# A change to a kernel

A Trainium2 kernel in Tile for eight cores. Each change is traced through the code before it is run; then its result is given, and at the end why.

## The inputs

From the reference program:

~~~python
kernel_name = 'mk_prb_d1_jaxref_r8_a4035f'
~~~

The reference program's inputs, by name, type and shape, before any split over the cores:

~~~text
L0_attn_hidden_states: bfloat16 [16, 256, 128]
L0_attn_Wq: bfloat16 [128, 128]
L0_attn_bq: bfloat16 [128]
L0_attn_Wk: bfloat16 [128, 128]
L0_attn_bk: bfloat16 [128]
L0_attn_Wv: bfloat16 [128, 128]
L0_attn_bv: bfloat16 [128]
L0_ffn_norm1_w: bfloat16 [128]
L0_ffn_norm2_w: bfloat16 [128]
L0_ffn_Wq: bfloat16 [128, 128]
L0_ffn_Wdkv: bfloat16 [64, 128]
L0_ffn_Wuk: bfloat16 [128, 64]
L0_ffn_Wuv: bfloat16 [128, 64]
L0_ffn_Wo: bfloat16 [128, 128]
L0_ffn_ln_g: bfloat16 [64]
L0_ffn_ln_b: bfloat16 [64]
L0_ffn_gate_w: bfloat16 [4, 128]
L0_ffn_gate_b: bfloat16 [4]
L0_ffn_W1: bfloat16 [4, 512, 128]
L0_ffn_b1: bfloat16 [4, 512]
L0_ffn_W2: bfloat16 [4, 128, 512]
L0_ffn_b2: bfloat16 [4, 128]
~~~

## The kernel

This version passes the check below.

~~~python
import ml_dtypes
import numpy as np
from concourse import bass, mybir
from concourse.libnrt import (
    CoreAddress,
    get_dma_mask_from_physical,
    logical_to_physical_core_id,
)
F32 = mybir.dt.float32
BF16 = mybir.dt.bfloat16
ACT = mybir.ActivationFunctionType
ALU = mybir.AluOpType
AX = mybir.AxisListType
ENG = mybir.EngineType
SAFE = 70.0
def input_shard_spec():
    return {"L0_attn_hidden_states": (("core_a", "core_b", "hbm"), None, None)}
def _consts():
    p = np.arange(128)
    ident = np.eye(128)
    rot = np.zeros((128, 128))
    for h in range(16):
        for d in range(4):
            rot[8 * h + d + 4, 8 * h + d] = -1.0
            rot[8 * h + d, 8 * h + d + 4] = 1.0
    jm = np.zeros((128, 4))
    jm[p, (p // 8) % 4] = 1.0
    ho = np.zeros((128, 16))
    ho[p, p // 8] = 1.0
    a = np.concatenate([ident, rot, jm, ho, np.ones((128, 1))], axis=1)
    freq = 1.0 / 10000.0 ** ((p % 4) / 4.0)
    ang = freq[:, None] * np.arange(256)[None, :]
    avg = np.zeros((128, 128))
    avg[p, p // 2] = 0.25
    row0 = np.zeros((128, 128))
    row0[0] = 1.0
    b = np.concatenate([np.cos(ang), np.sin(ang), avg, row0], axis=1)
    key = np.arange(256)[None, None, :]
    qry = 2 * p[:, None, None] + np.arange(2)[None, :, None]
    c = np.where(key <= qry, 0.0, -1e30).reshape(128, 512)
    return [t.astype(ml_dtypes.bfloat16) for t in (a, b, c)]
def kernel(tc, ins, outs):
    nc = tc.nc
    I = {k.replace("L0_", ""): v for k, v in ins.items()}
    out = outs[0]
    x_in = I["attn_hidden_states"]
    ca_np, cb_np, cc_np = _consts()
    ca_d = nc.inline_tensor(ca_np)
    cb_d = nc.inline_tensor(cb_np)
    cc_d = nc.inline_tensor(cc_np)
    v, s, g_, t_ = nc.vector, nc.scalar, nc.gpsimd, nc.tensor
    with (
        tc.sbuf_pool(name="sb", bufs=1) as sb,
        tc.psum_pool(name="psS", bufs=2) as psS,
        tc.psum_pool(name="psO", bufs=1) as psO,
        tc.psum_pool(name="psA", bufs=3) as psA,
    ):
        def T(shape, dt, name):
            return sb.tile(shape, dt, name=name)
        def R(shape, dt, name, bufs=2):
            return sb.tile(shape, dt, name=name, tag=name, bufs=bufs)
        def PA(shape, dt=F32):
            return psA.tile(shape, dt, name="pa", tag="pa")
        def PO(shape=(128, 2, 16, 9)):
            return psO.tile(list(shape), F32, name="po", tag="po")
        def PSS(shape, dt=F32):
            return psS.tile(shape, dt, name="S", tag="S")
        x = T([128, 4, 128], BF16, "x")
        nc.sync.dma_start(
            out=x[:].rearrange("p (b a) d -> p b (a d)", a=2), in_=x_in.rearrange("b (p a) d -> p b (a d)", a=2)
        )
        ca = T([128, ca_np.shape[1]], BF16, "ca")
        s.dma_start(out=ca[:], in_=ca_d[:, :])
        ident, IR = ca[:, 0:128], ca[:, 0:256]
        jmask, hones, one1 = ca[:, 256:260], ca[:, 260:276], ca[:, 276:277]
        cols = T([128, 4], BF16, "cols")
        def column(eng, k, nm, n=128):
            eng.dma_start(out=cols[0:n, k : k + 1], in_=I[nm].rearrange("(p o) -> p o", o=1))
        column(nc.sync, 0, "ffn_norm1_w")
        wdkv = T([64, 128], BF16, "wdkv")
        nc.sync.dma_start(out=wdkv[:], in_=I["ffn_Wdkv"][:, :])
        wq_f = T([128, 128], BF16, "wq_f")
        s.dma_start(out=wq_f[:], in_=I["ffn_Wq"][:, :])
        mhalf = T([128, 4], F32, "mhalf")
        v.memset(mhalf[:], -0.5)
        warm = T([128, 1], F32, "warm")
        s.activation(warm[:], mhalf[:, 0:1], ACT.Exp)
        cb = T([128, cb_np.shape[1]], BF16, "cb")
        nc.sync.dma_start(out=cb[:], in_=cb_d[:, :])
        cs = cb[:, 0:512].rearrange("p (a t) -> p a t", a=2)
        avg, row0 = cb[:, 512:640], cb[:, 640:768]
        column(g_, 2, "ffn_ln_g", 64)
        column(g_, 3, "ffn_ln_b", 64)
        wukv = T([128, 2, 64], BF16, "wukv")
        nc.sync.dma_start(out=wukv[:, 0, :], in_=I["ffn_Wuk"][:, :])
        nc.sync.dma_start(out=wukv[:, 1, :], in_=I["ffn_Wuv"][:, :])
        wqkv = T([128, 384], BF16, "wqkv")
        brow = T([128, 384], BF16, "brow")
        v.memset(brow[:], 0.0)
        for k, c in enumerate("qkv"):
            nc.sync.dma_start(out=wqkv[:, 128 * k : 128 * k + 128], in_=I["attn_W" + c][:, :])
        for k, c in enumerate("qkv"):
            nc.sync.dma_start(out=brow[0:1, 128 * k : 128 * k + 128], in_=I["attn_b" + c].rearrange("(o p) -> o p", o=1))
        gw = T([4, 128], BF16, "gw")
        nc.sync.dma_start(out=gw[:], in_=I["ffn_gate_w"][:, :])
        column(nc.sync, 1, "ffn_norm2_w")
        wo = T([128, 128], BF16, "wo")
        nc.sync.dma_start(out=wo[:], in_=I["ffn_Wo"][:, :])
        w1T = T([128, 4, 512], BF16, "w1T")
        nc.sync.dma_start_transpose(out=w1T[:].rearrange("p e h -> p (e h)").unsqueeze(1), in_=I["ffn_W1"].rearrange("e h d -> (e h) d"))
        w2T = T([128, 4, 512], BF16, "w2T")
        nc.sync.dma_start_transpose(out=w2T[:], in_=I["ffn_W2"].rearrange("e d h -> (e d) h"))
        gb = T([128, 4], BF16, "gb")
        nc.sync.dma_start(out=gb[:], in_=I["ffn_gate_b"].rearrange("(o p) -> o p", o=1).to_broadcast([128, 4]))
        n2b = T([128, 128], BF16, "n2b")
        nc.sync.dma_start(out=n2b[:], in_=I["ffn_norm2_w"].rearrange("(o p) -> o p", o=1).to_broadcast([128, 128]))
        b1 = T([128, 512], BF16, "b1")
        v.memset(b1[:], 0.0)
        nc.sync.dma_start(out=b1[0:4, :], in_=I["ffn_b1"][:, :])
        b2 = T([128, 128], BF16, "b2")
        v.memset(b2[:], 0.0)
        nc.sync.dma_start(out=b2[0:4, :], in_=I["ffn_b2"][:, :])
        cm = T([128, 2, 256], BF16, "cm")
        nc.sync.dma_start(out=cm[:].rearrange("p a c -> p (a c)"), in_=cc_d[:, :])
        tie = T([128, 2, 4], F32, "tie")
        for e in range(4):
            v.memset(tie[:, :, e], 4.0 - e)
        vx = T([128, 4, 16, 9], BF16, "vx")
        g_.memset(vx[:], 1.0)
        oh16 = T([128, 2, 2, 128], BF16, "oh16")
        v.memset(oh16[:], 0.0)
        ones = T([128, 128], BF16, "ones")
        v.memset(ones[:], 1.0)
        P1z = [T([128, 2, 4, 256], BF16, f"P1z{n}") for n in range(4)]
        for n in range(4):
            if n < 2:
                v.memset(P1z[n][:, :, :, 0:128], 0.0)
        bad = T([128, 1], BF16, "bad")
        v.memset(bad[:], 0.0)
        colf = T([128, 4], F32, "colf")
        xn16 = T([128, 4, 128], BF16, "xn16")
        h116 = T([128, 4, 128], BF16, "h116")
        nmr = T([128, 4], F32, "nmr")
        hT = T([128, 512], BF16, "hT")
        xT = T([128, 512], BF16, "xT")
        xrT = T([128, 512], BF16, "xrT")
        mv = T([128, 4, 2], F32, "mv")
        ve = T([128, 2, 4], F32, "ve")
        rr = T([128, 2, 4], F32, "rr")
        rstd, rh = rr[:, 0, :], rr[:, 1, :]
        def ln_stats(b):
            s2 = slice(2 * b, 2 * b + 2)
            sts = []
            for i in (2 * b, 2 * b + 1):
                sts.append(R([128, 6], F32, "st", 4))
                v.bn_stats(sts[-1][:], x[:, i, :])
            for k, i in enumerate((2 * b, 2 * b + 1)):
                v.bn_aggr(mv[:, i, :], sts[k][:])
            v.tensor_scalar(ve[:, 1, s2], mv[:, s2, 1], 1.0 + 1e-6, 1e-11, ALU.mult, ALU.add)
            g_.tensor_tensor(rh[:, s2], ve[:, 1, s2], mhalf[:, 0:2], ALU.pow)
        def ln_rstd():
            v.tensor_scalar(ve[:, 0, :], mv[:, :, 1], 1e-5, None, ALU.add)
            g_.tensor_tensor(rstd, ve[:, 0, :], mhalf[:], ALU.pow)
        def ln_h(b):
            pt = PA([128, 256], BF16)
            for k, i in enumerate((2 * b, 2 * b + 1)):
                v.tensor_scalar(h116[:, i, :], x[:, i, :], mv[:, i, 0:1], rh[:, i : i + 1], ALU.subtract, ALU.mult)
                t_.transpose(pt[:, 128 * k : 128 * k + 128], h116[:, i, :], ident)
            dst = hT[:, 256 * b : 256 * b + 256].rearrange("p (c a) -> p a c", a=2)
            src = pt[:].rearrange("p (a c) -> p a c", a=2)
            s.copy(dst, src)
        wqT = T([128, 256], BF16, "wqT")
        wdT = T([128, 64], BF16, "wdT")
        wkvT = T([64, 384], BF16, "wkvT")
        def mla_weights_q():
            p = PA([128, 64])
            t_.matmul(p[:], wdkv[:], ident[0:64, 0:64], start=True, stop=True)
            s.activation(wdT[:], p[:], ACT.Copy, scale=colf[:, 0:1])
            p = PA([128, 256])
            t_.matmul(p[:], wq_f[:], IR, start=True, stop=True)
            s.activation(wqT[:], p[:], ACT.Copy, scale=colf[:, 0:1])
        def mla_weights_kv():
            p = PA([64, 384])
            t_.matmul(p[:, 0:256], wukv[:, 0, :], IR, start=True, stop=True)
            t_.matmul(p[:, 256:384], wukv[:, 1, :], ident, start=True, stop=True)
            s.copy(wkvT[:], p[:])
        qT = T([128, 4, 512], BF16, "qT")
        qra = T([128, 512], BF16, "qra")
        kT = T([128, 512], BF16, "kT")
        latT = T([64, 512], BF16, "latT")
        lat = T([128, 4, 64], BF16, "lat")
        mvl = T([128, 4, 2], F32, "mvl")
        rl = T([128, 4], F32, "rl")
        jmf = T([128, 4], F32, "jmf")
        pzs, pqs, pts, pvs, pks, pxs = {}, {}, {}, {}, {}, {}
        def mla_z(b):
            s2 = slice(2 * b, 2 * b + 2)
            pz = pzs[b] = PO([128, 2, 64]) if b == 0 else PSS([128, 2, 64])
            for k in range(2):
                i = 2 * b + k
                t_.matmul(pz[:, k, :], hT[:, 128 * i : 128 * i + 128], wdT[:], start=True, stop=True)
        def mla_zstats(b):
            s2 = slice(2 * b, 2 * b + 2)
            pz = pzs[b]
            sts = [R([128, 6], F32, "st", 4) for k in range(2)]
            for k in range(2):
                v.bn_stats(sts[k][:], pz[:, k, :])
            for k in range(2):
                v.bn_aggr(mvl[:, 2 * b + k, :], sts[k][:])
            tm2 = R([128, 2], F32, "tm2")
            v.tensor_scalar(tm2[:], mvl[:, s2, 1], 1e-5, None, ALU.add)
            g_.tensor_tensor(rl[:, s2], tm2[:], mhalf[:, 0:2], ALU.pow)
        def mla_q(b):
            sl = slice(256 * b, 256 * b + 256)
            pq = PSS([128, 2, 256])
            for k in range(2):
                t_.matmul(pq[:, k, :], wqT[:, 128 * k : 128 * k + 128], hT[:, sl], start=True, stop=True)
            pqs[b] = pq
        def mla_qrope(b):
            sl = slice(256 * b, 256 * b + 256)
            qc = R([128, 2, 256], BF16, "qc")
            v.tensor_tensor(qc[:], pqs[b][:], cs, ALU.mult)
            v.tensor_tensor(qra[:, sl], qc[:, 0, :], qc[:, 1, :], ALU.add)
        def mla_qmask(b):
            sl = slice(256 * b, 256 * b + 256)
            for j in range(4):
                v.tensor_scalar(qT[:, j, sl], qra[:, sl], jmask[:, j : j + 1], None, ALU.mult)
        def mla_lat(b):
            sl = slice(256 * b, 256 * b + 256)
            pt = PA([64, 2, 128], BF16)
            for k in range(2):
                i = 2 * b + k
                v.tensor_scalar(lat[:, i, :], pzs[b][:, k, :], mvl[:, i, 0:1], rl[:, i : i + 1], ALU.subtract, ALU.mult)
                t_.transpose(pt[:, k, :], lat[:, i, :], ident)
            pts[b] = pt
        def mla_latT(b):
            sl = slice(256 * b, 256 * b + 256)
            pt = pts[b]
            s.activation(latT[:, sl], pt[:].rearrange("p a c -> p (a c)"), ACT.Identity, bias=colf[0:64, 3:4], scale=colf[0:64, 2:3])
        def mla_kv(b):
            s2 = slice(2 * b, 2 * b + 2)
            sl = slice(256 * b, 256 * b + 256)
            pk = PA([128, 2, 256])
            for k in range(2):
                t_.matmul(pk[:, k, :], wkvT[:, 128 * k : 128 * k + 128], latT[:, sl], start=True, stop=True)
            pv = PA([128, 2, 128])
            for k in range(2):
                i = 2 * b + k
                t_.matmul(pv[:, k, :], latT[:, 128 * i : 128 * i + 128], wkvT[:, 256:384], start=True, stop=True)
            pks[b], pvs[b] = pk, pv
        def mla_krope(b):
            sl = slice(256 * b, 256 * b + 256)
            kc = R([128, 2, 256], BF16, "qc")
            v.tensor_tensor(kc[:], pks[b][:], cs, ALU.mult)
            v.tensor_tensor(kT[:, sl], kc[:, 0, :], kc[:, 1, :], ALU.add)
        def mla_v(b):
            s2 = slice(2 * b, 2 * b + 2)
            pv = pvs[b]
            s.copy(
                vx[:, s2, :, 0:8].rearrange("p a h d -> p (a h) d"),
                pv[:].rearrange("p a (h d) -> p (a h) d", d=8),
            )
        sqk = T([128, 2, 512], BF16, "sqk")
        mqk = T([16, 2], F32, "mqk")
        flag = T([1, 1], mybir.dt.int32, "flag")
        def bound_square(n):
            src = (qra, kT)[n]
            g_.tensor_tensor(sqk[:, n, :], src[:], src[:], ALU.mult)
        def bound_max(n):
            p = PA([16, 512])
            t_.matmul(p[:], hones, sqk[:, n, :], start=True, stop=True)
            v.tensor_reduce(mqk[:, n : n + 1], p[:], AX.X, ALU.max)
        def bound_flag():
            ok = T([16, 1], F32, "ok")
            v.tensor_tensor(ok[:], mqk[:, 0:1], mqk[:, 1:2], ALU.mult)
            v.tensor_scalar(ok[:], ok[:], 8.0 * SAFE ** 2, None, ALU.is_lt)
            v.tensor_scalar(bad[0:16, :], ok[:], -1.0, 1.0, ALU.mult, ALU.add)
            p = PA([1, 1])
            t_.matmul(p[:], bad[:], one1, start=True, stop=True)
            v.tensor_copy(flag[:], p[:])
        attn = T([128, 4, 128], BF16, "attn")
        scale = float(8.0 ** -0.5)
        def normalise(b, po):
            rs = R([128, 2, 16], F32, "rs")
            v.reciprocal(rs[:], po[:, :, :, 8])
            v.tensor_tensor(
                attn[:, 2 * b : 2 * b + 2, :].rearrange("p a (h d) -> p (a h) d", d=8),
                po[:, :, :, 0:8].rearrange("p a h d -> p (a h) d"),
                rs[:].rearrange("p a h -> p (a h)").unsqueeze(2).to_broadcast([128, 32, 8]),
                ALU.mult,
            )
        def att_scores(b, n):
            c0 = 256 * b
            gp, r = n % 2, n // 2
            S = PSS([128, 2, 512])
            for gi in range(2):
                g = 2 * gp + gi
                rows = slice(32 * g, 32 * g + 32)
                if r == 0:
                    lhs, rhs = kT[rows, c0 + 128 : c0 + 256], qT[rows, :, c0 + 128 : c0 + 256]
                else:
                    lhs, rhs = kT[rows, c0 : c0 + 128], qT[rows, 2 * r - 2 : 2 * r, c0 : c0 + 256]
                t_.matmul(S[:, gi, :], lhs, rhs, start=True, stop=True, tile_position=(32 * g, 0))
            return S
        masks = []
        def att_exp(b, n, S):
            gp, r = n % 2, n // 2
            if r == 0:
                P = P1z[2 * b + gp][:].rearrange("p g j q -> p (g j) q")[:, :, 128:256]
                s.activation(P, S[:].rearrange("p g (j q) -> p (g j) q", j=4), ACT.Exp, scale=scale)
                masks.append(g_.affine_select(P, P, pattern=[[0, 8], [1, 128]], compare_op=ALU.is_ge, fill=0.0, base=0, channel_multiplier=-1))
                return None
            P = R([128, 4, 256], BF16, "P0", 4)
            s.activation(P[:].rearrange("p j q -> p (j q)"), S[:].rearrange("p g c -> p (g c)"), ACT.Exp, scale=scale)
            g_.affine_select(
                P[:, :, 0:128], P[:, :, 0:128], pattern=[[0, 4], [1, 128]],
                compare_op=ALU.is_ge, fill=0.0, base=0, channel_multiplier=-1,
            )
            return P
        def att_pv(b, n, P, po):
            gp, r = n % 2, n // 2
            for gi in range(2):
                for jj in range(2):
                    j = 2 * r - 2 + jj
                    h = 4 * (2 * gp + gi) + j
                    for k in range(2):
                        t_.matmul(po[:, k, h, :], P1z[2 * b + gp][:, gi, j, k::2], vx[:, 2 * b + 1, h, :], start=True, stop=False)
                        t_.matmul(po[:, k, h, :], P[:, 2 * gi + jj, k::2], vx[:, 2 * b, h, :], start=False, stop=True)
        def attention_max(b):
            po = PO()
            for k in range(2):
                for g in range(4):
                    rows = slice(32 * g, 32 * g + 32)
                    sc = R([128, 4, 256], F32, "sc", 1)
                    for hh in range(2):
                        S = PSS([128, 2, 256])
                        for jj in range(2):
                            t_.matmul(
                                S[:, jj, :], qT[rows, 2 * hh + jj, 256 * b + k : 256 * b + 256 : 2], kT[rows, 256 * b : 256 * b + 256],
                                start=True, stop=True, tile_position=(32 * g, 0),
                            )
                        v.scalar_tensor_tensor(
                            sc[:, 2 * hh : 2 * hh + 2], S[:], scale, cm[:, k, :].unsqueeze(1).to_broadcast([128, 2, 256]), ALU.mult, ALU.add
                        )
                    mx = R([128, 4], F32, "mx", 1)
                    v.tensor_reduce(mx[:], sc[:], AX.X, ALU.max)
                    v.tensor_tensor(sc[:], sc[:], mx[:].unsqueeze(2).to_broadcast([128, 4, 256]), ALU.subtract)
                    pe = R([128, 4, 256], BF16, "pe", 1)
                    s.activation(pe[:], sc[:], ACT.Exp)
                    pp = PA([128, 4, 2, 128], BF16)
                    for j in range(4):
                        for c in range(2):
                            t_.transpose(pp[:, j, c, :], pe[:, j, 128 * c : 128 * c + 128], ident)
                    peT = R([128, 4, 2, 128], BF16, "peT", 1)
                    v.tensor_copy(peT[:], pp[:])
                    for j in range(4):
                        h = 4 * g + j
                        for c in range(2):
                            t_.matmul(po[:, k, h, :], peT[:, j, c, :], vx[:, 2 * b + c, h, :], start=(c == 0), stop=(c == 1))
            normalise(b, po)
        eq = T([128, 4, 128], BF16, "eq")
        kn = T([128, 4, 128], BF16, "kn")
        kv = T([128, 4, 128], BF16, "kv")
        qeT = T([128, 512], BF16, "qeT")
        nmx = T([128, 4, 2], F32, "nmx")
        sm = T([128, 4, 2], F32, "sm")
        rsm = T([128, 4, 2], F32, "rsm")
        base = T([128, 4, 128], F32, "base")
        pls = {}
        def lm_x(b):
            pt = PA([128, 2, 128], BF16)
            for k in range(2):
                i = 2 * b + k
                s.activation(xn16[:, i, :], x[:, i, :], ACT.Identity, bias=nmr[:, i : i + 1], scale=rstd[:, i : i + 1])
                t_.transpose(pt[:, k, :], xn16[:, i, :], ident)
            pxs[b] = pt
        def lm_xT(b):
            pt = pxs[b]
            s.copy(xT[:, 256 * b : 256 * b + 256], pt[:].rearrange("p a c -> p (a c)"))
        def lm_proj(i):
            pl = pls[i] = PA([128, 384])
            t_.matmul(pl[:], xT[:, 128 * i : 128 * i + 128], wqkv[:], start=True, stop=False)
            t_.matmul(pl[:], row0, brow[:], start=False, stop=True)
        def lm_max(i):
            pl = pls[i]
            v.tensor_reduce(nmx[:, i, :], pl[:, 0:256].rearrange("p (a c) -> p a c", a=2), AX.X, ALU.max, negate=True)
        def lm_exp(i):
            pl = pls[i]
            s.activation(eq[:, i, :], pl[:, 0:128], ACT.Exp, bias=nmx[:, i, 0:1], accum_out=sm[:, i, 0:1])
            s.activation(kn[:, i, :], pl[:, 128:256], ACT.Exp, bias=nmx[:, i, 1:2], accum_out=sm[:, i, 1:2])
        def lm_kn(i):
            pl = pls[i]
            v.reciprocal(rsm[:, i, :], sm[:, i, :])
            v.tensor_scalar(kn[:, i, :], kn[:, i, :], rsm[:, i, 1:2], None, ALU.mult)
            v.tensor_tensor(kv[:, i, :], kn[:, i, :], pl[:, 256:384], ALU.mult)
        def landmark_b(b):
            pt = PA([128, 2, 128], BF16)
            for k in range(2):
                t_.transpose(pt[:, k, :], eq[:, 2 * b + k, :], ident)
            v.tensor_copy(qeT[:, 256 * b : 256 * b + 256], pt[:].rearrange("p a c -> p (a c)"))
            pm = PA([128, 128])
            for k in range(2):
                t_.matmul(pm[:], avg, kn[:, 2 * b + k, :], start=(k == 0), stop=(k == 1))
            klm = R([128, 128], BF16, "klm")
            v.tensor_copy(klm[:], pm[:])
            yield
            pmg = PA([128, 2, 128])
            for k in range(2):
                t_.matmul(pmg[:, 1, :], kn[:, 2 * b + k, :], kv[:, 2 * b + k, :], start=(k == 0), stop=(k == 1))
            t_.matmul(pmg[:, 0, :], klm[:], klm[:], start=True, stop=True)
            mg = R([128, 2, 128], BF16, "mg")
            v.tensor_copy(mg[:], pmg[:])
            yield
            pg = PA([128, 128])
            t_.matmul(pg[:], mg[:, 0, :], mg[:, 1, :], start=True, stop=True)
            MG = R([128, 128], BF16, "MG")
            v.tensor_copy(MG[:], pg[:])
            yield
            pl2 = PA([128, 2, 128])
            for k in range(2):
                i = 2 * b + k
                t_.matmul(pl2[:, k, :], qeT[:, 128 * i : 128 * i + 128], MG[:], start=True, stop=True)
            for k in range(2):
                i = 2 * b + k
                v.scalar_tensor_tensor(base[:, i, :], pl2[:, k, :], rsm[:, i, 0:1], x[:, i, :], ALU.mult, ALU.add)
            yield
        woX = T([128, 136], BF16, "woX")
        gwf = T([128, 4], F32, "gwf")
        gw16 = T([128, 8], BF16, "gw16")
        wgf = T([128, 4], F32, "wgf")
        sgw = T([128, 4], F32, "sgw")
        lgx = T([128, 4, 4], F32, "lgx")
        def hi_lo(dst, src):
            v.tensor_copy(dst[:, 0:4], src)
            v.tensor_tensor(dst[:, 4:8], src, dst[:, 0:4], ALU.subtract)
        def gate_weights():
            v.tensor_copy(colf[:, 1:2], cols[:, 1:2])
            p = PA([128, 4])
            t_.matmul(p[:], gw[:], ident[0:4, 0:4], start=True, stop=True)
            v.tensor_scalar(gwf[:], p[:], colf[:, 1:2], None, ALU.mult)
            hi_lo(gw16, gwf[:])
            p = PA([128, 128], BF16)
            t_.transpose(p[:], wo[:], ident)
            v.tensor_copy(woX[:, 0:128], p[:])
            yield
            p = PA([128, 2, 2, 4])
            t_.matmul(p[:, 0].rearrange("p a c -> p (a c)"), wo[:], gw16[:], start=True, stop=True)
            t_.matmul(p[:, 1].rearrange("p a c -> p (a c)"), ones[:], gw16[:], start=True, stop=True)
            pc = R([128, 2, 2, 4], F32, "pc")
            v.tensor_copy(pc[:], p[:])
            v.tensor_tensor(wgf[:], pc[:, 0, 0, :], pc[:, 0, 1, :], ALU.add)
            v.tensor_tensor(sgw[:], pc[:, 1, 0, :], pc[:, 1, 1, :], ALU.add)
            hi_lo(woX[:, 128:136], wgf[:])
            p = PA([128, 4, 128], BF16)
            for i in range(4):
                t_.transpose(p[:, i, :], x[:, i, :], ident)
            v.tensor_copy(xrT[:], p[:].rearrange("p a c -> p (a c)"))
            yield
            p = PA([128, 4, 2, 4])
            for i in range(4):
                t_.matmul(p[:, i].rearrange("p a c -> p (a c)"), xrT[:, 128 * i : 128 * i + 128], gw16[:], start=True, stop=True)
            lt = R([128, 4, 2, 4], F32, "lt")
            v.tensor_copy(lt[:], p[:])
            v.tensor_tensor(lgx[:], lt[:, :, 0, :], lt[:, :, 1, :], ALU.add)
            v.tensor_tensor(
                lt[:, :, 0, :], mv[:, :, 0].unsqueeze(2).to_broadcast([128, 4, 4]),
                sgw[:].unsqueeze(1).to_broadcast([128, 4, 4]), ALU.mult,
            )
            v.tensor_tensor(lgx[:], lgx[:], lt[:, :, 0, :], ALU.subtract)
            v.tensor_tensor(lgx[:], lgx[:], rstd.unsqueeze(2).to_broadcast([128, 4, 4]), ALU.mult)
            yield
        bs2 = T([128, 4, 128], F32, "bs2")
        osb = T([128, 4, 128], BF16, "osb")
        attnT = T([128, 512], BF16, "attnT")
        def tail(b):
            s2 = slice(2 * b, 2 * b + 2)
            pt = PA([128, 2, 128], BF16)
            for k in range(2):
                t_.transpose(pt[:, k, :], attn[:, 2 * b + k, :], ident)
            v.tensor_copy(attnT[:, 256 * b : 256 * b + 256], pt[:].rearrange("p a c -> p (a c)"))
            pw = PA([128, 2, 136]) if b == 0 else PO((128, 2, 136))
            t_.matmul(pw[:, :, 0:128], ident, xn16[:, s2, :], start=True, stop=False)
            yield
            for k in range(2):
                i = 2 * b + k
                t_.matmul(pw[:, k, 0:128], attnT[:, 128 * i : 128 * i + 128], woX[:, 0:128], start=False, stop=False)
                t_.matmul(pw[:, k, 128:136], attnT[:, 128 * i : 128 * i + 128], woX[:, 128:136], start=False, stop=(k == 1))
            ss = R([128, 2], F32, "ss")
            for k in range(2):
                sq = R([128, 128], F32, "sq", 4)
                s.activation(sq[:], pw[:, k, 0:128], ACT.Square, scale=float(128.0 ** -0.5), accum_out=ss[:, k : k + 1])
            lg = R([128, 2, 4], F32, "lg")
            v.tensor_tensor(lg[:], pw[:, :, 128:132], lgx[:, s2, :], ALU.add)
            v.tensor_tensor(lg[:], pw[:, :, 132:136], lg[:], ALU.add)
            yield
            r2 = R([128, 2], F32, "r2")
            v.tensor_scalar(ss[:], ss[:], 1e-6, None, ALU.add)
            g_.tensor_tensor(r2[:], ss[:], mhalf[:, 0:2], ALU.pow)
            yield
            lm = R([128, 2], F32, "lm")
            for k in range(2):
                v.scalar_tensor_tensor(lg[:, k, :], lg[:, k, :], r2[:, k : k + 1], gb[:], ALU.mult, ALU.add)
            x2r = R([128, 2, 128], BF16, "x2r")
            v.tensor_reduce(lm[:], lg[:], AX.X, ALU.max)
            v.scalar_tensor_tensor(x2r[:, 0, :], pw[:, 0, 0:128], r2[:, 0:1], n2b[:], ALU.mult, ALU.mult)
            for k in range(2):
                v.scalar_tensor_tensor(lg[:, k, :], lg[:, k, :], lm[:, k : k + 1], tie[:, k, :], ALU.is_ge, ALU.mult)
            lt = R([128, 2], F32, "lt2")
            v.tensor_reduce(lt[:], lg[:], AX.X, ALU.max)
            v.scalar_tensor_tensor(x2r[:, 1, :], pw[:, 1, 0:128], r2[:, 1:2], n2b[:], ALU.mult, ALU.mult)
            oh = R([128, 2, 4], F32, "oh")
            v.tensor_tensor(oh[:], lg[:], lt[:].unsqueeze(2).to_broadcast([128, 2, 4]), ALU.is_equal)
            v.tensor_tensor(oh16[:, b, :, 0:4], lg[:], lt[:].unsqueeze(2).to_broadcast([128, 2, 4]), ALU.is_equal)
            yield
            xmT = R([128, 4, 2, 128], BF16, "xmT")
            for k in range(2):
                xm = R([128, 4, 128], BF16, "xm", 4)
                pxm = PA([128, 4, 128], BF16)
                for e in range(4):
                    if k == 0 or b == 0:
                        v.tensor_scalar(xm[:, e, :], x2r[:, k, :], oh[:, k, e : e + 1], None, ALU.mult)
                    else:
                        s.activation(xm[:, e, :], x2r[:, k, :], ACT.Copy, scale=oh[:, k, e : e + 1])
                    t_.transpose(pxm[:, e, :], xm[:, e, :], ident)
                v.tensor_copy(xmT[:, :, k, :], pxm[:])
                yield
            po = PA([128, 2, 128], BF16)
            for k in range(2):
                t_.transpose(po[:, k, :], oh16[:, b, k, :], ident)
            ohT = R([128, 256], BF16, "ohT")
            s.copy(ohT[:], po[:].rearrange("p a c -> p (a c)"))
            for k in range(2):
                t_.matmul(pw[:, k, 0:128], ohT[:, 128 * k : 128 * k + 128], b2[:], start=False, stop=True, skip_group_check=True)
            v.tensor_tensor(bs2[:, s2, :], base[:, s2, :], pw[:, :, 0:128], ALU.add)
            yield
            hsb = R([128, 4, 256], BF16, "hsb")
            for j in range(4):
                H = PSS([128, 256])
                for e in range(4):
                    t_.matmul(H[:], w1T[:, e, 128 * j : 128 * j + 128], xmT[:, e].rearrange("p k c -> p (k c)"), start=(e == 0), stop=False)
                t_.matmul(H[:], b1[:, 128 * j : 128 * j + 128], ohT[:], start=False, stop=True)
                if j % 2 == 0:
                    s.activation(hsb[:, j, :], H[:], ACT.Relu)
                else:
                    v.tensor_scalar(hsb[:, j, :], H[:], 0.0, None, ALU.max)
                yield
            for k in range(2):
                i = 2 * b + k
                py = PSS([128, 4, 128])
                for j in range(4):
                    t_.matmul(py[:], hsb[:, j, 128 * k : 128 * k + 128], w2T[:, j], start=(j == 0), stop=(j == 3))
                for e in range(4):
                    dst = bs2[:, i, :] if e < 3 else osb[:, i, :]
                    v.scalar_tensor_tensor(dst, py[:, e, :], oh[:, k, e : e + 1], bs2[:, i, :], ALU.mult, ALU.add)
                yield
        recv = T([128, 8, 4, 128], BF16, "recv")
        ov = out.rearrange("(r b) (p a) d -> r p b (a d)", b=2, a=2)
        def step(gen, n=1):
            for _ in range(n):
                next(gen, None)
        def run(gen):
            for _ in gen:
                pass
        with tc.manual_schedule(engines={ENG.PE, ENG.Activation, ENG.DVE, ENG.Pool}):
            ln_stats(0)
            ln_stats(1)
            v.tensor_copy(colf[:, 0:1], cols[:, 0:1])
            ln_rstd()
            mla_weights_q()
            ln_h(0)
            ln_h(1)
            mla_z(0)
            mla_q(0)
            mla_z(1)
            mla_zstats(0)
            v.scalar_tensor_tensor(nmr[:], mv[:, :, 0], -1.0, rstd, ALU.mult, ALU.mult)
            mla_weights_kv()
            mla_zstats(1)
            for n in (2, 3):
                g_.memset(P1z[n][:, :, :, 0:128], 0.0)
            v.tensor_copy(colf[0:64, 2:4], cols[0:64, 2:4])
            mla_lat(0)
            lm_x(0)
            mla_latT(0)
            lm_xT(0)
            mla_kv(0)
            mla_qrope(0)
            lm_x(1)
            mla_v(0)
            mla_qmask(0)
            lm_proj(0)
            lm_xT(1)
            mla_krope(0)
            mla_lat(1)
            lm_max(0)
            S = {0: att_scores(0, 0)}
            mla_q(1)
            mla_qrope(1)
            P = {0: att_exp(0, 0, S[0])}
            mla_latT(1)
            S[1] = att_scores(0, 1)
            gw_, lb0, lb1 = gate_weights(), landmark_b(0), landmark_b(1)
            t0, t1 = tail(0), tail(1)
            def fill(n):
                if n == 0:
                    mla_qmask(1)
                    mla_kv(1)
                elif n == 1:
                    lm_exp(0)
                    lm_kn(0)
                    mla_krope(1)
                    bound_square(0)
                elif n == 2:
                    mla_v(1)
                    lm_proj(1)
                    lm_max(1)
                elif n == 3:
                    lm_exp(1)
                    lm_kn(1)
                    lm_proj(2)
                    lm_max(2)
                elif n == 4:
                    lm_exp(2)
                    lm_kn(2)
                    lm_proj(3)
                    lm_max(3)
                elif n == 5:
                    bound_square(1)
                    lm_exp(3)
                    lm_kn(3)
                    step(gw_)
                elif n == 6:
                    step(gw_, 2)
                elif n == 7:
                    step(t0)
                    step(gw_)
                    step(lb0)
                elif n == 8:
                    step(t0)
                    step(lb0, 2)
                elif n == 9:
                    step(t0)
                    step(lb0)
                elif n == 10:
                    step(t0)
                else:
                    step(t0, 2)
            po = {}
            for n in range(12):
                if n:
                    P[n] = att_exp(n // 6, n % 6, S[n])
                if n + 2 < 12:
                    S[n + 2] = att_scores((n + 2) // 6, (n + 2) % 6)
                m = n - 1
                if m % 6 == 2:
                    po[m // 6] = PO()
                if m >= 0 and m % 6 >= 2:
                    att_pv(m // 6, m % 6, P[m], po[m // 6])
                if m % 6 == 5 and m > 0:
                    normalise(m // 6, po[m // 6])
                fill(n)
            att_pv(1, 5, P[11], po[1])
            normalise(1, po[1])
            step(t1)
            step(t0)
            step(lb1, 2)
            step(t1)
            step(t0)
            step(t1)
            step(lb1, 2)
            bound_max(0)
            step(t0)
            step(t1)
            step(t0)
            step(t1, 2)
            step(t0)
            step(t1)
            run(t0)
            bound_max(1)
            bound_flag()
            run(t1)
            unsafe = nc.values_load(
                flag[0:1, 0:1], engines=[ENG.PE, ENG.Activation, ENG.DVE, ENG.Pool], min_val=0, max_val=16
            )
        with tc.If(unsafe != 0, preferred_fallthrough_block=False):
            for b in range(2):
                attention_max(b)
                run(tail(b))
        tc.hold_ready_signals([list(range(8))], behind=masks[1].ins)
        with tc.collective(replica_groups=[list(range(8))], shared_outs=[recv[:]], sems=1) as cc:
            for arm in tc.SwitchCoreId([ENG.Pool, ENG.SP, ENG.Activation], n=128):
                rank = arm.logical % 8
                chip0 = arm.logical - rank
                if rank:
                    dst = logical_to_physical_core_id(chip0, arm.node_id_4)
                    ca_ = CoreAddress.from_physical(dst)
                    cc.remote_dma(
                        recv[:, rank, :, :], osb[:], remote_sem=cc.sems[0],
                        pid=ca_.pnc, routing_id=ca_.rid,
                        dma_engine_mask=get_dma_mask_from_physical(arm.pa.phys, dst),
                    )
                else:
                    cc.wait_entry_barrier(synchronizes=[recv[:]])
                    total = 0
                    for r in range(1, 8):
                        src = logical_to_physical_core_id(chip0 + r, arm.node_id_4)
                        total += bin(get_dma_mask_from_physical(src, arm.pa.phys)).count("1")
                    nc.sync.dma_start(out=ov[0], in_=osb[:].rearrange("p (b a) d -> p b (a d)", a=2))
                    cc.wait_inc(cc.sems[0], total, acquire=[recv[:]])
                    rv = recv[:].rearrange("p r (b a) d -> p r b (a d)", a=2)
                    for eng, lo, hi in ((nc.sync, 1, 4), (nc.scalar, 4, 8)):
                        for b in range(2):
                            eng.dma_start(out=ov[lo:hi, :, b].rearrange("r p f -> p r f"), in_=rv[:, lo:hi, b])
~~~

## The check

Each version is built for the chip and then run in the instruction-level simulator with its race detector on. The run must end, and the outputs must be finite and agree with the reference within bounds. A version can fail by a data race, a semaphore race, a deadlock, NaN or inf, wrong values, a read of memory that it has not written, or a refusal by the build. The simulator fills memory that was never written with NaN and refuses most reads of bytes that still belong to an earlier tile. Tile gives a tile its slot at its first write; tiles of one tag take their slots in the order in which the code first writes them, while other ready work may be reordered; a deadlock over slots is found when the kernel is built. The race detector takes semaphore waits and drains, with what follows from them, as order. Queue order serves between TensorE's matmuls and transposes, except in the row-tile case below; on another engine it does not order a compute instruction's write after an earlier compute instruction's read, whatever the distance. It also counts as data races, when nothing orders them, two engines on one PSUM bank and 32-partition quadrant, reads included; two matmuls from different row tiles of one tiling mode into one bank and quadrant; and two Pool instructions in which different Q7 cores both read or both write the same 16 partitions, the cores being counted from each operand's start partition. A wait on an engine's compute instruction covers its earlier compute instructions. Most reads of SBUF or PSUM bytes last written under another tensor's name are refused, padding included.

## Change 1, to the kernel above

~~~diff
--- before.py
+++ after.py
@@ -192,10 +192,11 @@
         mvl = T([128, 4, 2], F32, "mvl")
         rl = T([128, 4], F32, "rl")
         jmf = T([128, 4], F32, "jmf")
+        po_z = PO([128, 4, 64])
         pzs, pqs, pts, pvs, pks, pxs = {}, {}, {}, {}, {}, {}
         def mla_z(b):
             s2 = slice(2 * b, 2 * b + 2)
-            pz = pzs[b] = PO([128, 2, 64]) if b == 0 else PSS([128, 2, 64])
+            pz = pzs[b] = po_z[:, 2 * b : 2 * b + 2, :]
             for k in range(2):
                 i = 2 * b + k
                 t_.matmul(pz[:, k, :], hT[:, 128 * i : 128 * i + 128], wdT[:], start=True, stop=True)
@@ -544,15 +545,19 @@
                 else:
                     v.tensor_scalar(hsb[:, j, :], H[:], 0.0, None, ALU.max)
                 yield
-            for k in range(2):
-                i = 2 * b + k
-                py = PSS([128, 4, 128])
+            pys = []
+            for k in range(2):
+                i = 2 * b + k
+                py = PA([128, 4, 128])
                 for j in range(4):
                     t_.matmul(py[:], hsb[:, j, 128 * k : 128 * k + 128], w2T[:, j], start=(j == 0), stop=(j == 3))
-                for e in range(4):
-                    dst = bs2[:, i, :] if e < 3 else osb[:, i, :]
-                    v.scalar_tensor_tensor(dst, py[:, e, :], oh[:, k, e : e + 1], bs2[:, i, :], ALU.mult, ALU.add)
+                pys.append(py)
                 yield
+            for k, e in ((0, 0), (0, 1), (1, 0), (0, 2), (1, 1), (0, 3), (1, 2), (1, 3)):
+                i = 2 * b + k
+                dst = bs2[:, i, :] if e < 3 else osb[:, i, :]
+                v.scalar_tensor_tensor(dst, pys[k][:, e, :], oh[:, k, e : e + 1], bs2[:, i, :], ALU.mult, ALU.add)
+            yield
         recv = T([128, 8, 4, 128], BF16, "recv")
         ov = out.rearrange("(r b) (p a) d -> r p b (a d)", b=2, a=2)
         def step(gen, n=1):
@@ -571,10 +576,10 @@
             ln_h(1)
             mla_z(0)
             mla_q(0)
-            mla_z(1)
+            mla_weights_kv()
             mla_zstats(0)
             v.scalar_tensor_tensor(nmr[:], mv[:, :, 0], -1.0, rstd, ALU.mult, ALU.mult)
-            mla_weights_kv()
+            mla_z(1)
             mla_zstats(1)
             for n in (2, 3):
                 g_.memset(P1z[n][:, :, :, 0:128], 0.0)
@@ -590,65 +595,73 @@
             mla_qmask(0)
             lm_proj(0)
             lm_xT(1)
+            mla_q(1)
             mla_krope(0)
+            S = {0: att_scores(0, 0)}
+            mla_qrope(1)
+            S[1] = att_scores(0, 1)
+            lm_max(0)
             mla_lat(1)
-            lm_max(0)
-            S = {0: att_scores(0, 0)}
-            mla_q(1)
-            mla_qrope(1)
             P = {0: att_exp(0, 0, S[0])}
-            mla_latT(1)
-            S[1] = att_scores(0, 1)
             gw_, lb0, lb1 = gate_weights(), landmark_b(0), landmark_b(1)
             t0, t1 = tail(0), tail(1)
-            def fill(n):
+            def before(n):
                 if n == 0:
+                    lm_proj(1)
                     mla_qmask(1)
+                elif n == 1:
+                    mla_latT(1)
+                    lm_exp(0)
+                    lm_max(1)
+                elif n == 2:
                     mla_kv(1)
-                elif n == 1:
-                    lm_exp(0)
+                    lm_exp(1)
+                elif n == 3:
+                    lm_proj(2)
+                elif n == 4:
+                    lm_proj(3)
+            def after(n):
+                if n == 1:
                     lm_kn(0)
-                    mla_krope(1)
                     bound_square(0)
                 elif n == 2:
+                    mla_krope(1)
                     mla_v(1)
-                    lm_proj(1)
-                    lm_max(1)
+                    lm_kn(1)
                 elif n == 3:
-                    lm_exp(1)
-                    lm_kn(1)
-                    lm_proj(2)
                     lm_max(2)
-                elif n == 4:
                     lm_exp(2)
                     lm_kn(2)
-                    lm_proj(3)
+                    step(gw_)
+                elif n == 4:
                     lm_max(3)
-                elif n == 5:
-                    bound_square(1)
                     lm_exp(3)
                     lm_kn(3)
                     step(gw_)
+                elif n == 5:
+                    bound_square(1)
+                    step(gw_)
+                    step(lb0)
                 elif n == 6:
-                    step(gw_, 2)
+                    step(gw_)
+                    step(lb0)
                 elif n == 7:
                     step(t0)
-                    step(gw_)
                     step(lb0)
                 elif n == 8:
                     step(t0)
-                    step(lb0, 2)
+                    step(lb0)
                 elif n == 9:
                     step(t0)
-                    step(lb0)
                 elif n == 10:
                     step(t0)
-                else:
-                    step(t0, 2)
+                elif n == 11:
+                    step(t0)
             po = {}
             for n in range(12):
                 if n:
                     P[n] = att_exp(n // 6, n % 6, S[n])
+                before(n)
                 if n + 2 < 12:
                     S[n + 2] = att_scores((n + 2) // 6, (n + 2) % 6)
                 m = n - 1
@@ -658,25 +671,29 @@
                     att_pv(m // 6, m % 6, P[m], po[m // 6])
                 if m % 6 == 5 and m > 0:
                     normalise(m // 6, po[m // 6])
-                fill(n)
+                after(n)
             att_pv(1, 5, P[11], po[1])
             normalise(1, po[1])
+            step(t1)
+            step(t0)
             step(t1)
             step(t0)
             step(lb1, 2)
             step(t1)
             step(t0)
-            step(t1)
             step(lb1, 2)
             bound_max(0)
             step(t0)
             step(t1)
             step(t0)
-            step(t1, 2)
+            step(t1)
             step(t0)
             step(t1)
+            step(t0)
+            step(t1)
+            bound_max(1)
+            step(t1)
             run(t0)
-            bound_max(1)
             bound_flag()
             run(t1)
             unsafe = nc.values_load(
~~~

### Trace

1. Hunks in order.
- `po_z = PO([128, 4, 64])`: one psO tile, 4*64*4 = 1024 B per partition, replaces a PO tile for b=0 and a PSS tile for b=1. `pzs[b]` becomes a slice of it.
- End of `tail`: `py` moves from tag S to tag pa, both `py` are kept in `pys`, and the eight combines move to a new segment after the second `yield`. One more yield per tail.
- `mla_weights_kv()` and `mla_z(1)` change places around `mla_zstats(0)`.
- Prologue: `mla_q(1)`, the two first scores, `mla_qrope(1)`, `lm_max(0)` and `mla_lat(1)` are reordered. `mla_latT(1)` goes into the loop.
- `fill` splits into `before` (ahead of the scores) and `after`.
- The final interleaving of `t0`, `t1`, `lb1` and `bound_max(1)` changes.

2. PSUM space. Tag S is at most [128,2,512] fp32 = 4 KiB, two banks, times 2 = four banks. psO is one bank (largest use 2*16*9*4 = 1152 B). psA is three banks. The sum is eight, as before. A `py` of 4*128*4 = 2048 B fills one pa bank exactly, so the tag does not grow. No SBUF tile is added.

3. `po_z`. Does b=1 destroy b=0? `mla_z(0)` writes columns 0..127, `mla_z(1)` writes 128..255, each matmul `start=True, stop=True`. By the Trainium skill's PSUM page, first_mm clears the bank's bits and not its data, so columns 0..127 keep their values for `mla_lat(0)`. Nothing later accumulates into them. Data stands.

4. The same bank is now read by DVE (`bn_stats` of b=0) and written by PE (`mla_z(1)`), then read again by `mla_lat(0)`. Two engines on one bank and quadrant would be a conflict if unordered. Both are accesses to one tile through a slice, and same-bank pairs of two engines within a tensor are serialized by the tracker. Program order is z(0), zstats(0), z(1), zstats(1), lat(0), lat(1): each edge points backward, so no cycle appears. The slice of a slice, `pz[:, k, :]`, is ordinary indexing, as `ident[0:64, 0:64]` is.

5. psO has one slot. Does the next PO wait for something after it? `po[0] = PO()` is first written at n=3 (m=2). The last read of `po_z` is in `mla_lat(1)`, before the loop. `po[1]` comes at n=9, after `normalise(0)` at n=6. `pw` of `t1` follows `normalise(1)`. Each earlier tile is finished in program order first.

6. Tag S, 2 slots. `pq0` is written by `mla_q(0)` and last read in `mla_qrope(0)`. `mla_q(1)` takes pq1, S0 makes two, `mla_qrope(1)` ends pq1, S1 makes two. `att_exp(0,0)` ends S0 before S2 at n=0. At n=1 `att_exp(0,1)` ends S1 before S3. At n=9 S9 is consumed before S11. Live count never exceeds 2. The tail's H tiles each end in their own segment.

7. Tag pa, 3 slots, in program order. `mla_lat(0)` 1, `lm_x(0)` 2, `mla_latT(0)` and `lm_xT(0)` bring it to 0. `mla_kv(0)` gives pk, pv = 2; `lm_x(1)` 3; `mla_v(0)` 2; `lm_proj(0)` 3; `lm_xT(1)` 2; `mla_krope(0)` 1 (pl0). `mla_lat(1)` 2. n=0: `lm_proj(1)` 3 (pl0, pt1, pl1). n=1: `mla_latT(1)` 2, then `lm_kn(0)` 1. n=2: `mla_kv(1)` 3 (pl1, pk, pv), and `after(2)` returns it to 0. n=3: `lm_proj(2)` 1, ended by `lm_kn(2)` before `step(gw_)`. n=4 likewise with `lm_proj(3)`. Never a fourth, so no slot wait on a later instruction.

8. The late part of tag pa. `pw` of `t0` lives from n=7 to its segment 7; lb0's tiles at n=7 and 8 open at most one more. After the loop: t1 seg 1 (pt, ended inside), t0 seg 6 (pxm), t1 seg 2, t0 seg 7 (`po` ended, `pw` ended by `bs2`): at most 2. lb1's tiles are sequential. Then t0 segs 8, 9, 10, 11 interleave with t1 3, 4, 5, 6 and `bound_max(0)`. t0 seg 12 holds py0 (1); t1 seg 7 adds `po` (2) and ends it; `bound_max(1)` adds one and ends it; t1 seg 8 uses tag S. `run(t0)` adds py1 (2) and the combines end both. `bound_flag` then 1; `run(t1)` at most 2. No slot deadlock.

9. Data order in the loop. `lm_exp(0)` at n=1 follows `lm_max(0)`; `lm_exp(1)` at n=2 follows `lm_max(1)` at n=1; 2 and 3 are in order in `after`. `lm_proj(2)` needs `xT` of b=1, written by `lm_xT(1)`. `mla_kv(1)` at n=2 needs `latT` from n=1 and `wkvT`, now written even earlier. `S[6]` at n=4 needs `kT` of b=1 (`mla_krope(1)`, n=2) and `qT` (`mla_qmask(1)`, n=0). `att_pv(1, 2)` at n=9 reads `vx` from `mla_v(1)`. `bound_square(0)` at n=1 reads all of `qra`, complete since `mla_qrope(1)`. `bound_square(1)` is at n=5.

10. Could generator steps fall short? gw_ has three yields, stepped at n=3, 4, 5; the step at 6 only ends it. `woX` is complete at n=4 and `lgx` at n=5, before t0 seg 2 at n=8. lb0 is stepped at 5, 6, 7, 8, so `base` for b=0 exists before t0 seg 7; its first part reads `eq` and `kn` of 0 and 1, done by n=2. lb1 gets four steps before t1 seg 7. t0 has seg 5 at n=11. Both tails end in `run`, so `osb` is full.

11. The combine order: k=0 runs e = 0,1,2,3 and k=1 runs e = 0,1,2,3 in that list, each chained through its own `bs2[:, i, :]`, with e=3 to `osb`. `i` is recomputed. One PSUM tensor input each, plus SBUF inputs starting at partition 0: legal. The two `py` have separate banks, and the semaphores for the chain are generated.

12. Rotating SBUF tags. `qc`, 2 slots: qrope(0), krope(0), qrope(1), krope(1), each consumed at once. `hsb`, `xmT`, `oh`, `ohT`, 2 slots: one per tail here, and the later `tc.If` tails come after both end. `P0`, 4 slots: P[2..5] are consumed by n=6, P[8] begins at n=8. `masks[1]` is still the second mask, from n=1.

13. Row tiles: `att_scores` writes two row groups into `S[:, 0, :]` and `S[:, 1, :]`, separate banks, and a reused slot is first drained by DVE or ACT readers. In the fallback, `attention_max` ends its `po` before `tail(1)` takes PO.

14. Weighing: no operand lacks a writer, no slot count overruns, no order is reversed. The riskiest new access is PE writing the second half of `po_z` between DVE reads of the first; same-bank serialization within one tensor and the disjoint columns in `po_z[:, 2 * b : 2 * b + 2, :]` close it. The forecast is a pass.

Verdict before the run: it passes the check (chance of passing: 89 in 100).

### Result

The version passed the check.

## Why change 1 passed

A near version produced NaN or inf:

~~~text
concourse.bass_interp.WorkerFailure: Worker process crashed during simulation: 1 (exit code 1), 2 (exit code 1), 3 (exit code 1), 4 (exit code 1), 5 (exit code 1), 6 (exit code 1), 7 (exit code 1), 8 (exit code 1)
Worker 1 raised bass_rust.NonfiniteError: pa_363 has 32768 nan elements, 100%
(The other workers' errors are in this exception's `raised`, and on stderr.)
~~~

From that version to this one:

~~~diff
--- before.py
+++ after.py
@@ -656,5 +656,5 @@
                 elif n == 10:
                     step(t0)
-                else:
+                elif n == 11:
                     step(t0)
             po = {}
~~~

The easiest place to break was the split of `fill`. The old `fill` handled `n == 0` itself, so its closing `else` meant only n=11. The new `after` has no branch for n=0, and `after(n)` runs on every trip. The line `elif n == 11:` makes `after(0)` do nothing, so inside the loop `t0` is stepped at n=7, 8, 9, 10 and 11 only.

The near version has `else:` there, the only differing line. It also catches n=0, so `tail(0)` runs its first segment on the first trip. That segment transposes `attn[:, 2 * b + k, :]` into `pt = PA([128, 2, 128], BF16)`. The first writer of those bytes is `normalise(0, ...)`, at n=6. The dependency tracker has no earlier write to wait for, and the simulator fills unwritten memory with NaN. The message reports `pa_363` with 32768 NaN elements, 100%; 128*2*128 is 32768, the size of that `pt`; the segment's other pa tile, `pw`, has 128*2*136 = 34816 elements. The message does not name the source line.

The deciding rule comes from the check: memory never written holds NaN. In this version the first step of `t0` is at n=7, after `normalise` at n=6.

On a chip. No chip run of this version is shown, and a pass in the simulator leaves that open.

The trace in hindsight. The forecast was right. Step 10 decided it by counting generator steps: `gw_` three yields, `lb0` stepped at 5, 6, 7, 8, `t0` reaching segment 5 at n=11; the recount agrees. Step 10 never asked what `after` does at n=0, nor where `attn` is first written against `t0`'s first step, so the risk shown by the near version was covered only implicitly. The pass settles that the slots of steps 5 to 8 give no deadlock, which the build would have found, and, for the simulator, the `po_z` bank sharing of steps 3 and 4. Step 4 relied on the tracker's same-bank serialization, which is documented.

To carry over. When a dispatch function is split in two, list for each half which indices reach its final branch: a closing `else` takes over every index whose own branch moved away. Then check that each generator's first step comes after the writers of what it reads.
